# Reordering of the paired attention-score and exponent matmuls on the tensor engine, with half of each row-maximum step issued beside the exponent step

A Trainium2 kernel in raw Bass, reviewed for correctness before it was run.

## The reference

~~~python
import numpy as np
import jax
import jax.numpy as jnp
def _softmax(x, axis=-1):
    return jax.nn.softmax(x, axis=axis)
def _gelu(x):
    return jax.nn.gelu(x, approximate=True)
def _silu(x):
    return jax.nn.silu(x)
def _sigmoid(x):
    return jax.nn.sigmoid(x)
def _layernorm(x, axis=-1, eps=1e-05):
    m = jnp.mean(x, axis=axis, keepdims=True)
    v = jnp.var(x, axis=axis, keepdims=True)
    return (x - m) / jnp.sqrt(v + eps)
def _scatter_add(tgt, idx, src, axis=0):
    return tgt.at[idx].add(src)
def _segment_sum(src, seg, n):
    return jax.ops.segment_sum(src, seg, n)
kernel_name = 'mk_conv_preact_d1_conv_nhwc768_r4_1a7e5a'
def setup_inputs(seed: int=0):
    np.random.seed(seed)
    _w = jnp.asarray
    def _rec_inputs():
        import jax
        import jax.numpy as jnp
        _gk = jax.random.key(seed)
        x = -0.0005963 + 1.001 * jax.random.normal(jax.random.fold_in(_gk, 1), (2, 16, 32, 192), jnp.float32)
        return x
    x = _rec_inputs()
    def _L0_conv_setup():
        import jax, jax.numpy as jnp
        import numpy as np
        D_MODEL = 192
        N_HEADS = 12
        HEAD_DIM = D_MODEL // N_HEADS
        FFN_DIM = 768
        MAX_WAVELENGTH = 10000.0
        ROPE_PERCENT = 0.5
        NORM_EPS = 1e-05
        def _layernorm(x, g, b):
            mu = jnp.mean(x, axis=-1, keepdims=True)
            var = jnp.mean(jnp.square(x - mu), axis=-1, keepdims=True)
            return (x - mu) * jax.lax.rsqrt(var + NORM_EPS) * g + b
        def _apply_p_rope(x, positions):
            half = HEAD_DIM // 2
            rope_angles = int(ROPE_PERCENT * HEAD_DIM) // 2
            fraction = 2.0 * jnp.arange(rope_angles, dtype=jnp.float32) / HEAD_DIM
            timescale = jnp.concatenate([MAX_WAVELENGTH ** fraction, jnp.full((half - rope_angles,), jnp.inf, dtype=jnp.float32)])
            angles = positions[:, None].astype(jnp.float32) / timescale[None, :]
            sin = jnp.sin(angles)[None, None]
            cos = jnp.cos(angles)[None, None]
            x1, x2 = jnp.split(x, 2, axis=-1)
            return jnp.concatenate([x1 * cos - x2 * sin, x2 * cos + x1 * sin], axis=-1)
        def _forward(hidden_state, wq, bq, wk, bk, wv, bv, wo, bo, attn_biases, ln1_g, ln1_b, ln3_g, ln3_b, w1, b1, w2, b2):
            B, C, S, D = hidden_state.shape
            T = C * S
            flat = hidden_state.reshape(B, T, D)
            ni = _layernorm(flat, ln1_g, ln1_b)
            scaling = HEAD_DIM ** (-0.5)
            q = (ni @ wq + bq) * scaling
            k = ni @ wk + bk
            v = ni @ wv + bv
            to_heads = lambda t: t.reshape(B, T, N_HEADS, HEAD_DIM).transpose(0, 2, 1, 3)
            q, k, v = (to_heads(q), to_heads(k), to_heads(v))
            positions = jnp.arange(T)
            k = _apply_p_rope(k, positions)
            q = _apply_p_rope(q, positions)
            scores = jnp.einsum('bhtd,bhsd->bhts', q, k)
            variate_ids = positions // S
            same = (variate_ids[:, None] == variate_ids[None, :]).astype(scores.dtype)
            variate_bias = same[None, :, :] * attn_biases[:, 0][:, None, None] + (1.0 - same[None, :, :]) * attn_biases[:, 1][:, None, None]
            scores = scores + variate_bias[None]
            probs = jax.nn.softmax(scores, axis=-1)
            attn = jnp.einsum('bhts,bhsd->bhtd', probs, v)
            attn = attn.transpose(0, 2, 1, 3).reshape(B, T, D)
            attn = attn @ wo + bo
            flat = flat + attn
            ff_in = _layernorm(flat, ln3_g, ln3_b)
            ff = jax.nn.gelu(ff_in @ w1 + b1, approximate=False) @ w2 + b2
            flat = flat + ff
            return flat.reshape(B, C, S, D)
        key = jax.random.key(seed)
        ks = jax.random.split(key, 12)
        B, C, S = (2, 16, 32)
        init = lambda k, shape: jax.random.normal(k, shape, dtype=jnp.float32) * 0.02
        return {'hidden_state': jax.random.normal(ks[0], (B, C, S, D_MODEL), dtype=jnp.float32), 'wq': init(ks[1], (D_MODEL, D_MODEL)), 'bq': jnp.zeros((D_MODEL,), jnp.float32), 'wk': init(ks[2], (D_MODEL, D_MODEL)), 'bk': jnp.zeros((D_MODEL,), jnp.float32), 'wv': init(ks[3], (D_MODEL, D_MODEL)), 'bv': jnp.zeros((D_MODEL,), jnp.float32), 'wo': init(ks[4], (D_MODEL, D_MODEL)), 'bo': jnp.zeros((D_MODEL,), jnp.float32), 'attn_biases': init(ks[5], (N_HEADS, 2)), 'ln1_g': jnp.ones((D_MODEL,), jnp.float32), 'ln1_b': jnp.zeros((D_MODEL,), jnp.float32), 'ln3_g': jnp.ones((D_MODEL,), jnp.float32), 'ln3_b': jnp.zeros((D_MODEL,), jnp.float32), 'w1': init(ks[6], (D_MODEL, FFN_DIM)), 'b1': jnp.zeros((FFN_DIM,), jnp.float32), 'w2': init(ks[7], (FFN_DIM, D_MODEL)), 'b2': jnp.zeros((D_MODEL,), jnp.float32)}
    _L0_conv_all = _L0_conv_setup()
    _L0_conv_in = {k: v for k, v in _L0_conv_all.items() if k in ('wq', 'bq', 'wk', 'bk', 'wv', 'bv', 'wo', 'bo', 'attn_biases', 'ln1_g', 'ln1_b', 'ln3_g', 'ln3_b', 'w1', 'b1', 'w2', 'b2')}
    del _L0_conv_all
    return {'x': x, 'L0_conv_wq': _L0_conv_in['wq'], 'L0_conv_bq': _L0_conv_in['bq'], 'L0_conv_wk': _L0_conv_in['wk'], 'L0_conv_bk': _L0_conv_in['bk'], 'L0_conv_wv': _L0_conv_in['wv'], 'L0_conv_bv': _L0_conv_in['bv'], 'L0_conv_wo': _L0_conv_in['wo'], 'L0_conv_bo': _L0_conv_in['bo'], 'L0_conv_attn_biases': _L0_conv_in['attn_biases'], 'L0_conv_ln1_g': _L0_conv_in['ln1_g'], 'L0_conv_ln1_b': _L0_conv_in['ln1_b'], 'L0_conv_ln3_g': _L0_conv_in['ln3_g'], 'L0_conv_ln3_b': _L0_conv_in['ln3_b'], 'L0_conv_w1': _L0_conv_in['w1'], 'L0_conv_b1': _L0_conv_in['b1'], 'L0_conv_w2': _L0_conv_in['w2'], 'L0_conv_b2': _L0_conv_in['b2']}
def reference(x, L0_conv_wq, L0_conv_bq, L0_conv_wk, L0_conv_bk, L0_conv_wv, L0_conv_bv, L0_conv_wo, L0_conv_bo, L0_conv_attn_biases, L0_conv_ln1_g, L0_conv_ln1_b, L0_conv_ln3_g, L0_conv_ln3_b, L0_conv_w1, L0_conv_b1, L0_conv_w2, L0_conv_b2):
    import jax
    import jax.numpy as jnp
    def _L0_conv_ref(hidden_state, wq, bq, wk, bk, wv, bv, wo, bo, attn_biases, ln1_g, ln1_b, ln3_g, ln3_b, w1, b1, w2, b2):
        import jax, jax.numpy as jnp
        import numpy as np
        D_MODEL = 192
        N_HEADS = 12
        HEAD_DIM = D_MODEL // N_HEADS
        FFN_DIM = 768
        MAX_WAVELENGTH = 10000.0
        ROPE_PERCENT = 0.5
        NORM_EPS = 1e-05
        def _layernorm(x, g, b):
            mu = jnp.mean(x, axis=-1, keepdims=True)
            var = jnp.mean(jnp.square(x - mu), axis=-1, keepdims=True)
            return (x - mu) * jax.lax.rsqrt(var + NORM_EPS) * g + b
        def _apply_p_rope(x, positions):
            half = HEAD_DIM // 2
            rope_angles = int(ROPE_PERCENT * HEAD_DIM) // 2
            fraction = 2.0 * jnp.arange(rope_angles, dtype=jnp.float32) / HEAD_DIM
            timescale = jnp.concatenate([MAX_WAVELENGTH ** fraction, jnp.full((half - rope_angles,), jnp.inf, dtype=jnp.float32)])
            angles = positions[:, None].astype(jnp.float32) / timescale[None, :]
            sin = jnp.sin(angles)[None, None]
            cos = jnp.cos(angles)[None, None]
            x1, x2 = jnp.split(x, 2, axis=-1)
            return jnp.concatenate([x1 * cos - x2 * sin, x2 * cos + x1 * sin], axis=-1)
        def _forward(hidden_state, wq, bq, wk, bk, wv, bv, wo, bo, attn_biases, ln1_g, ln1_b, ln3_g, ln3_b, w1, b1, w2, b2):
            B, C, S, D = hidden_state.shape
            T = C * S
            flat = hidden_state.reshape(B, T, D)
            ni = _layernorm(flat, ln1_g, ln1_b)
            scaling = HEAD_DIM ** (-0.5)
            q = (ni @ wq + bq) * scaling
            k = ni @ wk + bk
            v = ni @ wv + bv
            to_heads = lambda t: t.reshape(B, T, N_HEADS, HEAD_DIM).transpose(0, 2, 1, 3)
            q, k, v = (to_heads(q), to_heads(k), to_heads(v))
            positions = jnp.arange(T)
            k = _apply_p_rope(k, positions)
            q = _apply_p_rope(q, positions)
            scores = jnp.einsum('bhtd,bhsd->bhts', q, k)
            variate_ids = positions // S
            same = (variate_ids[:, None] == variate_ids[None, :]).astype(scores.dtype)
            variate_bias = same[None, :, :] * attn_biases[:, 0][:, None, None] + (1.0 - same[None, :, :]) * attn_biases[:, 1][:, None, None]
            scores = scores + variate_bias[None]
            probs = jax.nn.softmax(scores, axis=-1)
            attn = jnp.einsum('bhts,bhsd->bhtd', probs, v)
            attn = attn.transpose(0, 2, 1, 3).reshape(B, T, D)
            attn = attn @ wo + bo
            flat = flat + attn
            ff_in = _layernorm(flat, ln3_g, ln3_b)
            ff = jax.nn.gelu(ff_in @ w1 + b1, approximate=False) @ w2 + b2
            flat = flat + ff
            return flat.reshape(B, C, S, D)
        return _forward(hidden_state, wq, bq, wk, bk, wv, bv, wo, bo, attn_biases, ln1_g, ln1_b, ln3_g, ln3_b, w1, b1, w2, b2)
    def _gn(v, G=32, eps=1e-05):
        B_, H_, W_, C_ = v.shape
        g = v.reshape(B_, H_, W_, G, C_ // G)
        m = jnp.mean(g, axis=(1, 2, 4), keepdims=True)
        s = jnp.var(g, axis=(1, 2, 4), keepdims=True)
        return ((g - m) / jnp.sqrt(s + eps)).reshape(v.shape)
    def _ln_c(v, eps=1e-06):
        m = jnp.mean(v, axis=-1, keepdims=True)
        s = jnp.var(v, axis=-1, keepdims=True)
        return (v - m) / jnp.sqrt(s + eps)
    def _ln_t(v, eps=1e-05):
        m = jnp.mean(v, axis=-1, keepdims=True)
        s = jnp.var(v, axis=-1, keepdims=True)
        return (v - m) / jnp.sqrt(s + eps)
    def _to_tokens(v):
        B_, H_, W_, C_ = v.shape
        return v.reshape(B_, H_ * W_, C_)
    def _from_tokens(t, like):
        return t.reshape(like.shape)
    x = x + _L0_conv_ref(_gn(x), L0_conv_wq, L0_conv_bq, L0_conv_wk, L0_conv_bk, L0_conv_wv, L0_conv_bv, L0_conv_wo, L0_conv_bo, L0_conv_attn_biases, L0_conv_ln1_g, L0_conv_ln1_b, L0_conv_ln3_g, L0_conv_ln3_b, L0_conv_w1, L0_conv_b1, L0_conv_w2, L0_conv_b2)
    return x
_drawn_inputs = setup_inputs
def setup_inputs(seed=0):
    import zlib
    import numpy as np
    out = dict(_drawn_inputs(seed))
    spreads = {'L0_conv_bq': (0.0, 0.8),
     'L0_conv_bk': (0.0, 0.8),
     'L0_conv_bv': (0.0, 0.598),
     'L0_conv_bo': (0.0, 0.369),
     'L0_conv_ln1_g': (1.0, 0.6),
     'L0_conv_ln1_b': (0.0, 0.8),
     'L0_conv_ln3_g': (1.0, 0.6),
     'L0_conv_ln3_b': (0.0, 2.0),
     'L0_conv_b1': (0.0, 0.557),
     'L0_conv_b2': (0.0, 0.331)}
    factors = {'L0_conv_wq': 8.0,
     'L0_conv_wk': 8.0,
     'L0_conv_wv': 8.0,
     'L0_conv_wo': 3.995,
     'L0_conv_attn_biases': 42.727}
    for name, (base, spread) in spreads.items():
        noise = np.random.default_rng([zlib.crc32(name.encode()), seed]).standard_normal(out[name].shape)
        drawn = base * np.exp(spread * noise) if base else spread * noise
        out[name] = jnp.asarray(drawn.astype(out[name].dtype))
    for name, factor in factors.items():
        out[name] = (out[name] * factor).astype(out[name].dtype)
    return out
~~~

## The kernel before

This version passed the check below.

Parts that the change does not touch are left out, as marked.

~~~python
import concourse.bass as bass
from concourse import mybir
from contextlib import ExitStack
fp32 = mybir.dt.float32
fp32r = mybir.dt.float32r
int32 = mybir.dt.int32
ALU = mybir.AluOpType
ACT = mybir.ActivationFunctionType
AX = mybir.AxisListType
P = 128
B, C, S, D = 2, 16, 32, 192
T = C * S
NT = T // P
NH, HD = 12, 16
F = 768
NF = F // P
GROUPS, GW = 32, D // 32
GJ = 4
NG = NH // GJ
EPS = 1e-5
KA, KB = P, D - P
DQK = 2 * D
ROW_BIAS, ROWS = 64, 100
HALF = 64
DATA = 3 * HD
NP = NH // 2
VW = 32
COL = {}
# ... lines 29 to 34 left out
NSMALL = _at
NW = 3 * D + D + F
NWS = 3 * D + F
NROW = 2 * D + D + D
NPROB = 8
PER = 2 * NT
STEPS_B = NH * NT // 2
EXP_LAG = 11
WORK_BANKS, EXP_BANKS, MAX_BANKS = (0, 1), (2, 3, 4), (5, 6, 7)
HEAD = (
# ... lines 45 to 54 left out
FILL = (
# ... lines 56 to 63 left out
    (9, ("proj", 1, 0)), (9, ("proj", 1, 1)),
    (11, ("proj", 1, 2)), (12, ("proj", 1, 3)), (12, ("warm", 0, 8)), (13, ("tr_qk", 1, 0)),
    (15, ("tr_qk", 1, 1)), (19, ("tr_qk", 1, 2)),
    (21, ("proj", 1, 4)), (23, ("proj", 1, 5)), (25, ("residual", 0, 0)), (26, ("residual", 1, 0)),
    (32, ("wsplit", 0, 1)), (43, ("tr_attn", 0, 0)), (44, ("tr_attn", 0, 1)),
    (45, ("out", 0, 0)), (47, ("out", 0, 1)), (49, ("stats3", 0, 0)), (49, ("stats3", 0, 1)),
    (49, ("stats3", 0, 2)), (49, ("stats3", 0, 3)), (51, ("z3", 0, 0)), (51, ("low3", 0, 0)),
    (51, ("low3", 0, 1)), (51, ("norm3", 0, 0)), (51, ("z3", 0, 1)), (52, ("z3", 0, 2)),
    (52, ("z3", 0, 3)), (53, ("norm3", 0, 1)),
)
TAIL = (
    ("up", 0, 0), ("tr_o", 1, 2), ("up", 0, 1), ("up", 0, 2), ("tr_attn", 1, 0),
    ("tr_attn", 1, 1), ("up", 0, 3), ("out", 1, 0), ("out", 1, 1), ("up", 0, 4),
    ("stats3", 1, 0), ("stats3", 1, 1), ("stats3", 1, 2), ("stats3", 1, 3), ("z3", 1, 0),
    ("z3", 1, 1), ("up", 0, 5), ("z3", 1, 2), ("z3", 1, 3), ("down", 0, 0),
    ("norm3", 1, 0), ("down", 0, 1), ("norm3", 1, 1), ("up", 1, 0), ("low3", 1, 0),
    ("up", 1, 1), ("up", 1, 2), ("up", 1, 3), ("low3", 1, 1), ("up", 1, 4),
    ("up", 1, 5), ("down", 1, 0), ("down", 1, 1),
)
MAXROW_AT, PV_AT, TR_O_AT = 1, 1, (5, 5, 5, 5, 5)
def schedule():
    slots = {}
    def put(k, *steps):
        slots.setdefault(k, []).extend(steps)
    for k in range(B * STEPS_B):
        b, u = divmod(k, STEPS_B)
        put(k, ("max", b, u))
        if u % PER == PER - 1:
            put(k, ("split", b, u // PER))
            put(k + MAXROW_AT, ("maxrow", b, u // PER))
        put(EXP_LAG + k, ("exp", b, u))
        if u % 2:
            put(EXP_LAG + k + PV_AT, ("pv", b, u // 2))
        if u % PER == PER - 1 and k < B * STEPS_B - 1:
            put(EXP_LAG + k + TR_O_AT[k // PER], ("tr_o", b, u // PER))
    for k, step in FILL:
        put(k, step)
    return [(k, step) for k in sorted(slots) for step in slots[k]]
SLOTS = schedule()
MIDDLE = [step for _, step in SLOTS]
STEPS = [*HEAD, *MIDDLE, *TAIL]
GROUP_LIST = [(b, g) for b in range(B) for g in range(NG)]
FILLING = ("direct", "wbias", "gn", "norm1", "norm3", "proj", "tr_qk", "stack", "maxrow", "pv", "tr_o", "tr_attn", "out",
           "up", "down")
def banks():
    bank, turn, before, last, given = {}, {}, {}, {}, {}
    free, n = tuple(range(8)), 0
    after_max = STEPS.index(("max", B - 1, STEPS_B - 1))
    for at, step in enumerate(STEPS):
        kind, b, i = step
        if step == MIDDLE[0]:
            free = WORK_BANKS + EXP_BANKS
            given |= {k: last.get(k) for k in MAX_BANKS}
        elif step == ("exp", 0, 0):
            free = WORK_BANKS
            given |= {k: last.get(k) for k in EXP_BANKS}
        elif at == after_max + 1:
            free = free + MAX_BANKS
        elif step == TAIL[0]:
            free = tuple(range(8))
        if kind not in FILLING:
            continue
        if kind == "pv" and i % NT:
            for table in (bank, turn):
                table[step] = table[(kind, b, i - 1)]
            continue
        if kind == "pv":
            group = NG * b + i // NT
            k = WORK_BANKS[group % 2]
            free = WORK_BANKS[(group + 1) % 2:][:1] + tuple(f for f in free if f not in WORK_BANKS)
        else:
            k = free[n % len(free)]
            n += 1
        bank[step] = k
        before[step] = last.get(k)
        turn[step] = turn[last[k]] + 1 if k in last else 1
        last[k] = step
    return bank, turn, before, given, set(STEPS[after_max:])
BANK, TURN, BEFORE, GIVEN, AFTER_MAX = banks()
LATER = {"act": {"proj": 1, "norm1": 1, "tr_qk": 1, "maxrow": 0, "pv": 0, "tr_attn": 1, "norm3": 1, "stack": 1},
         "dve": {"tr_qk": 1, "low1": 1, "low3": 2, "tr_o": 1, "out": 1}}
SLOT_OF = {step: k for k, step in SLOTS}
NEXT = {before: step for step, before in BEFORE.items()}
def order(engine):
    def at(slot_step):
        slot, step = slot_step
        product = (step[0].replace("low", "norm"), *step[1:])
        limit = SLOT_OF.get(NEXT.get(product), slot + 5)
        later = LATER[engine].get(step[0], 0) + (step[0] == "proj" and step[2] >= NT)
        return max(slot, min(slot + later, limit))
    return [*HEAD, *(step for _, step in sorted(SLOTS, key=at)), *TAIL]
NTH = {}
for _s in STEPS:
    NTH[_s] = 1 + sum(1 for t in NTH if t[0] == _s[0])
for _s in STEPS:
    if _s[0] == "tr_qk":
        NTH[_s] += 1
    if _s[0] == "pv":
        NTH[_s] = NG * _s[1] + _s[2] // NT + 1
def build(nc, x, small, wa, wb, w2, rows, keyrows, table, out):
    ctx = ExitStack()
    with ctx:
        def sb(name, shape, dt=fp32):
            return ctx.enter_context(nc.sbuf_tensor(name, shape, dt))
        def sem(name):
            return ctx.enter_context(nc.semaphore(name))
        def view(ap, *dims):
            return bass.AP(tensor=ap.tensor, offset=ap.offset, ap=[list(ap.ap[0]), *[list(d) for d in dims]])
        x_sb = sb("x_sb", [P, B, NT, D])
        y_sb = sb("y_sb", [P, B, NT, D])
# ... lines 174 to 195 left out
        qk_l = sb("qk_l", [P, 3, T], fp32r)
        q_st = sb("q_st", [P, B, NP, T], fp32r)
        k_st = sb("k_st", [P, B, NP, T], fp32r)
        probs = sb("probs", [P, NPROB, T])
        negmax = sb("negmax", [P, NT, GJ])
        negmax_p = sb("negmax_p", [P, NT, 2, HALF], fp32r)
        q_max = sb("q_max", [P, 2, T], fp32r)
        k_one = sb("k_one", [P, 2, P], fp32r)
        ident_r = sb("ident_r", [P, P], fp32r)
        base_r = q_st[:, B - 1, NP - 1, :]
        o_sb = base_sb
        b1_sb = sb("b1_sb", [P, NF])
# ... lines 208 to 231 left out
        ps = [ctx.enter_context(nc.psum_tensor(f"bank{i}", [P, T], fp32))[:, :] for i in range(8)]
        scr = nc.dram_tensor("qk_scratch", (B, NG, 2 * GJ, 4 * HD, T), fp32, kind="Internal").ap()
# ... lines 234 to 266 left out
        scr_ok = [sem(f"scr_ok{c}") for c in range(3)]
        st_ok = [sem(f"st_ok{g}") for g in range(NG)]
        st_const = [sem(f"st_const{b}") for b in range(B)]
        bias_rows = [sem(f"bias_rows{b}") for b in range(B)]
# ... lines 271 to 276 left out
        coef_ok = sem("coef_ok")
        max_filled = sem("max_filled")
        max_ok = sem("max_ok")
        split_ok = sem("split_ok")
# ... lines 281 to 317 left out
        def col(name, rows_=slice(None)):
            return small_sb[rows_, COL[name][0]:COL[name][1]]
        def work(step):
            return ps[BANK[step]]
        WRITES = 64
        def halves(i):
            return slice(HALF * i, HALF * (i + 1))
        FIRST = (P, 0)
        ROPES = ([(0, 0), (0, 1), (0, 2), (1, 3)], [(0, 3), (1, 0), (1, 1), (1, 2)])
        def rope(eng, e, b, n):
            times = ROPES[e].index((b, n))
            before = ROPES[e][times - 1] if times else None
            eng.wait_ge(proj_ok, (NT + 2) * b + n + 1)
            first = FIRST[b] // HD
            heads = 2 * NH - first
            low, high = qk_sb[:, n, first:, 0:4], qk_sb[:, n, first:, 8:12]
            both = view(qk_sb[:, n, first], [HD, heads], [HD // 2, 2], [1, 4])
            own, partner = rot[:, e, 0, first:], rot[:, e, 1, first:]
            at = slice(4 * n, 4 * n + 4)
            if before:
# ... lines 338 to 346 left out
        def wait_stacks(eng, b, p):
            g = p // 2
            if b == 0 and g == 0:
                eng.wait_ge(stacked_q, p + 1)
                eng.wait_ge(stacked_k, p + 1)
                return
            eng.wait_ge(st_ok[g], 64 * (b + (g > 0)))
            eng.wait_ge(st_const[b], 32)
            if b:
                eng.wait_ge(bias_rows[b], 32)
        def wait_pv(eng, i):
            g, t = divmod(i // GJ, NT)
            if t == NT - 1:
                wait_filled(eng, ("pv", g // NG, NT * (g % NG) + t))
            else:
                eng.wait_ge(pv_used, (NT - 1) * g + t + 1)
        PIECES = ((0, 3 * D, 0, col("g1")), (4 * D, 4 * D + F, 3 * D, col("g3")))
# ... lines 364 to 371 left out
        def _(sp):
# ... lines 373 to 386 left out
            sp.dma_start(w2_sb[:], w2).then_inc(w2_in, 16)
            def constant_rows(b, first):
                for i in range(2):
                    rows_ = slice(HALF * i + DATA, HALF * (i + 1))
# ... lines 391 to 403 left out
            for step in STEPS:
                kind, b, n = step
                if kind == "tr_qk" and (b or n):
                    if b and n == 0:
# ... lines 408 to 410 left out
                        for i in range(2):
                            rows_ = slice(HALF * i + DATA, HALF * (i + 1))
                            sp.dma_start(k_st[rows_, 1].bitcast(fp32), k_st[rows_, 0].bitcast(fp32)).then_inc(bias_rows[1], 16)
                    blocks = scr[b, n].rearrange("h (k r) t -> h k r t", k=4)
                    sp.wait_ge(h_ok, NG * b + n + 1)
                    for k in (1, 2):
                        sp.dma_start(blocks[:, k], qk_h[:, n, :].bitcast(fp32)).then_inc(scr_ok[n], 16)
                    sp.wait_ge(l_ok, NG * b + n + 1)
                    for k in range(2):
                        sp.dma_start(blocks[GJ * k:GJ * (k + 1), 3 * k], qk_l[halves(k), n, :].bitcast(fp32)).then_inc(scr_ok[n], 16)
                    load_group(b, n)
                if kind == "down":
# ... lines 423 to 426 left out
        def _(pool):
# ... lines 428 to 447 left out
            def selections():
# ... lines 449 to 451 left out
                for n in range(GJ):
                    jj, is_k = divmod(n, 2)
                    for part, at, times in ((0, HD * (1 - is_k), 2), (1, 2 * HD * is_k, 1)):
                        dst = view(sel[part][:, P * n + at:], [HALF, 2], [HD, times], [1, HD])
                        src = view(col("ident")[:, HALF * is_k + 2 * HD * jj:], [HD, 2], [0, times], [1, HD])
                        pool.tensor_copy(dst, src).then_inc(sel_ok, 1)
            def constants():
# ... lines 459 to 461 left out
                pool.wait_ge(pairs_ok, 1)
                for jj in range(2):
                    pool.tensor_scalar(k_one[:, jj, :], col("ident"), 0.0, pair_rows[:, jj:jj + 1], ALU.mult, ALU.add)\
                        .then_inc(one_ok, 1)
            def bias_rows_of_keys():
                pool.wait_ge(coef_ok, 1)
                for p in range(2, NP):
                    pool.tensor_scalar(k_st[:, 0, p, :], base_sb[:], coef[:, 1, p:p + 1], coef[:, 3, p:p + 1],
                                       ALU.mult, ALU.add).then_inc(bias_rows[0], 1)
            rstds = 0
# ... lines 472 to 479 left out
            for step in STEPS:
# ... lines 481 to 494 left out
                if step == ("scale", 1, 0):
                    bias_rows_of_keys()
                if kind == "proj" and (b, n) in ROPES[1]:
                    rope(pool, 1, b, n)
                if kind in ("stats1", "stats3") and n == NT - 1:
                    pool.wait_ge(stats_ok, b + 1 + (B if kind == "stats3" else 0))
                    rsqrt(rstd[:], mv[:, :, 1], NT)
# ... lines 502 to 506 left out
                if kind == "residual":
# ... lines 508 to 515 left out
                    pool.tensor_tensor(y_sb[:, b], y_sb[:, b], bor, ALU.add).then_inc(ybo_ok, 1)
                if kind == "z3" and n == 0:
                    pool.wait_ge(flat_ok, 2 * b + 2)
                    pool.wait_ge(xb2_ok, b + 1)
                    pool.tensor_tensor(x_sb[:, b], flat, x_sb[:, b], ALU.add).then_inc(res_ok, 1)
        @block.scalar
        def _(act):
# ... lines 523 to 530 left out
            act.activation(sq[:, 0:1], mean_w[:, 0:1], ACT.Sqrt).then_inc(std_ok, 1)
            exps = 0
            for step in order("act"):
                kind, b, n = step
# ... lines 535 to 564 left out
                if kind in ("norm1", "norm3"):
# ... lines 566 to 571 left out
                    act.activation(dst[0:m, :], work(step)[0:m, :], ACT.Copy)\
                       .then_inc(n1h_ok if kind == "norm1" else n3h_ok, 1)
                if kind == "z1" and b == 1:
                    if n == 0:
                        act.wait_ge(shift_ok, 2)
# ... lines 577 to 592 left out
                if kind == "tr_qk":
                    wait_filled(act, step)
                    if b and n:
                        act.wait_ge(scr_ok[n], WRITES)
                    elif b:
                        wait_filled(act, ("stack", 0, GJ - 1))
                    act.activation(qk_h[:, n, :], work(step), ACT.Copy, scale=col("qscale")).then_inc(h_ok, 1)
                if kind == "stack" and n % 2:
                    wait_filled(act, step)
                    act.wait_ge(coef_ok, 1)
                    act.activation(k_st[:, 0, n // 2, :], work(step), ACT.Identity, bias=coef[:, 3, n // 2:n // 2 + 1],
                                   scale=coef[:, 1, n // 2:n // 2 + 1]).then_inc(stacked_k, 1)
                if kind == "maxrow":
                    wait_filled(act, step)
                    if NTH[step] > 2:
                        act.wait_ge(exp_filled, GJ * NT * (NTH[step] - 2))
                    act.activation(q_max[:, (NTH[step] - 1) % 2, :], work(step), ACT.Copy).then_inc(mrow_ok, 1)
                if kind == "exp":
                    for _ in range(2):
                        if exps >= NPROB:
                            wait_pv(act, exps - NPROB)
                        act.wait_ge(exp_filled, exps + 1)
                        act.activation(probs[:, exps % NPROB, :], ps[EXP_BANKS[exps % len(EXP_BANKS)]], ACT.Exp)\
                           .then_inc(exp_ok, 1)
                        exps += 1
                if kind == "pv" and n % NT == NT - 1:
                    wait_filled(act, step)
                    if NTH[step] > 1:
# ... lines 621 to 634 left out
                if kind == "up":
                    wait_filled(act, step)
                    act.wait_ge(wbias_ok, 4)
                    act.activation(hid_sb[:, b, n, :], work(step), ACT.Gelu, bias=b1_sb[:, n:n + 1]).then_inc(hid_ok, 1)
        @block.tensor
        def _(pe):
            ident = col("ident")
            def turn(step, src, m, ok=None, count=0):
                for t in range(NT):
                    if ok is rope_ok:
                        pe.wait_ge(rope_ok[t], count + 1)
                    elif ok is not None:
                        pe.wait_ge(ok, count + t + 1)
                    mm = pe.transpose(work(step)[0:m, P * t:P * (t + 1)], src(t), ident)
                return mm
            def contract(dst, left, right, more=False):
                pairs = ((0, 0), (0, 1), (1, 0), (2, 2), (2, 3))
                for k, (i, j) in enumerate(pairs):
                    mm = pe.matmul(dst, left(i), right(j), start=(k == 0), stop=(k == len(pairs) - 1 and not more))
                return mm
            def weights(lo, hi):
                return lambda j: (wa_h, wa_l, wb_h, wb_l)[j][:, lo:hi]
            def tile(t):
                return slice(P * t, P * (t + 1))
            pe.wait_ge(const_ok, 1)
            maxs = exps = 0
            taken_back = []
            def wait_max_bank(i=0):
                bank = MAX_BANKS[(maxs + i) % len(MAX_BANKS)]
                if maxs + i >= len(MAX_BANKS):
                    pe.wait_ge(max_ok, maxs + i + 1 - len(MAX_BANKS))
                elif GIVEN[bank]:
                    wait_read(pe, GIVEN[bank])
            def wait_exp_bank(i):
                bank = EXP_BANKS[(exps + i) % len(EXP_BANKS)]
                if exps + i >= len(EXP_BANKS):
                    pe.wait_ge(exp_ok, exps + i + 1 - len(EXP_BANKS))
                elif GIVEN[bank]:
                    wait_read(pe, GIVEN[bank])
            for at, step in enumerate(STEPS):
                kind, b, n = step
                if kind in FILLING:
                    if BEFORE.get(step):
                        wait_read(pe, BEFORE[step])
                    if step in AFTER_MAX and BANK[step] in EXP_BANKS + MAX_BANKS and not BANK[step] in taken_back:
                        taken_back.append(BANK[step])
                        pe.wait_ge(exp_ok if BANK[step] in EXP_BANKS else max_ok, NT * NH * B)
                    w = work(step)
                if kind == "warm":
                    following = next((s for s in HEAD[at:] if s in BANK), None)
                    if following is None:
                        wait_max_bank()
                        bank = MAX_BANKS[maxs % len(MAX_BANKS)]
                    else:
                        if BEFORE[following]:
                            wait_read(pe, BEFORE[following])
                        bank = BANK[following]
                    pe.matmul(ps[bank][:, 0:2 * P], mean_w[:], view(mean_w[:], [0, 2], [1, P]), start=True, stop=True)
                if kind == "wbias":
                    pe.wait_ge(small_in, 16)
                    pe.wait_ge(wa_in, 16)
                    pe.wait_ge(wb_in, 32)
                    if n in (0, 3):
                        if n == 3:
                            pe.wait_ge(wbias_ok, NTH[("wbias", 0, 1)])
                        shifts = (col("c1"), bv_sb)[n == 3]
                        lo, hi = ((0, DQK), (3 * D, 4 * D))[n == 3]
                        for c, (wt, m) in enumerate(((wa_sb, KA), (wb_sb, KB))):
                            mm = pe.matmul(w[:, 0:hi - lo], view(shifts[0:m, c:c + 1], [0, P]), wt[0:m, lo:hi],
                                           start=(c == 0), stop=(c == 1))
                    else:
                        shifts = col(("c1", "c3")[n == 2])
                        parts = ((DQK, KA), (DQK + KA, KB)) if n == 1 else [(4 * D + P * j, P) for j in range(NF)]
                        for j, (lo, width) in enumerate(parts):
                            for c, (wt, m) in enumerate(((wa_sb, KA), (wb_sb, KB))):
                                mm = pe.matmul(w[0:width, j:j + 1], wt[0:m, lo:lo + width], shifts[0:m, c:c + 1],
                                               start=(c == 0), stop=(c == 1))
                if kind == "gn":
                    for k in range(2):
# ... lines 714 to 720 left out
                if kind == "direct":
# ... lines 722 to 724 left out
                        pe.wait_ge(bias_ok, 1)
                        pe.wait_ge(const_ok, 2)
                    else:
                        pe.wait_ge(swap_ok, 10)
                    left = weights(0, P) if n == 0 else lambda j: swapped[j]
                    for k, (i, j) in enumerate(((0, 0), (1, 0), (0, 1), (2, 2), (3, 2))):
                        pe.matmul(w, left(i), n1[j][:], start=(k == 0), stop=False)
                    mm = pe.matmul(w, (bias_p[:, 0:P], bias_s[:])[n], view(share[:, 0:1], [0, T]), start=False, stop=True)
                if kind == "proj":
                    if n == 0:
                        pe.wait_ge(n1l_ok, 2 * b + 2)
                        pe.wait_ge(wl_ok[0], 2)
                        pe.wait_ge(bias_ok, 1)
                        pe.wait_ge(const_ok, 2)
                    if n < NT:
                        lo = FIRST[b]
                        contract(w[:, lo:DQK], lambda i: n1[i][:, tile(n)], weights(lo, DQK), more=True)
                        mm = pe.matmul(w[:, lo:DQK], share[:], bias_p[:, lo:], start=False, stop=True)
                    else:
                        for k in range(2):
                            mm = contract(w[:, D * k:D * (k + 1)], lambda i: n1[i][:, tile(2 * (n - NT) + k)],
                                          weights(DQK, 3 * D))
                if kind == "stack":
                    if n == 0:
                        pe.wait_ge(sel_ok, 2 + 2 * GJ)
                        pe.wait_ge(ident_ok, 1)
                        pe.wait_ge(base_ok, 1)
                        pe.wait_ge(l_ok, 1)
                    pe.matmul(w, sel[0][:, P * n:P * (n + 1)], qk_h[:, 0, :], start=True, stop=False)
                    pe.matmul(w, sel[1][:, P * n:P * (n + 1)], qk_l[:, 0, :], start=False, stop=False)
                    mm = pe.matmul(w, ident_r[:], base_r, start=False, stop=True)
                if kind == "tr_qk":
                    mm = turn(step, lambda t: view(qk_sb[:, t, 2 * GJ * n, :], [1, P]), P, rope_ok, b)
                if kind == "maxrow":
                    pe.wait_ge(split_ok, NTH[step])
                    pe.wait_ge(ident_ok, 1)
                    for t in range(NT):
                        mm = pe.matmul(w[:, tile(t)], negmax_p[:, t].rearrange("p a j -> p (a j)"), ident_r[:],
                                       start=True, stop=True)
                if kind == "max":
                    p, t = divmod(n, NT)
                    if t == 0:
                        wait_stacks(pe, b, p)
                    for i in range(2):
                        wait_max_bank(i)
                    for i in range(2):
                        pe.matmul(ps[MAX_BANKS[(maxs + i) % len(MAX_BANKS)]], q_st[halves(i), b, p, tile(t)],
                                  k_st[halves(i), b, p, :], start=True, stop=True).then_inc(max_filled, 1)
                    maxs += 2
                if kind == "exp":
                    g, t, jj = n // PER, n % PER // 2, n % 2
                    p = 2 * g + jj
                    if n % PER == 0:
                        pe.wait_ge(mrow_ok, NG * b + g + 1)
                        pe.wait_ge(one_ok, 2)
                    for i in range(2):
                        wait_exp_bank(i)
                    pair = [ps[EXP_BANKS[(exps + i) % len(EXP_BANKS)]] for i in range(2)]
                    for i in range(2):
                        pe.matmul(pair[i], k_st[halves(i), b, p, tile(t)], q_st[halves(i), b, p, :], start=True, stop=False)
                    for i in range(2):
                        pe.matmul(pair[i], k_one[halves(i), jj, :], q_max[halves(i), (NG * b + g) % 2, :],
                                  start=False, stop=True).then_inc(exp_filled, 1)
                    exps += 2
                if kind == "pv":
                    g, t = divmod(n, NT)
                    first = NH * NT * b + GJ * n
                    if n == 0:
                        pe.wait_ge(proj_ok, (NT + 2) * (b + 1))
                    pe.wait_ge(exp_ok, first + GJ)
                    for j in range(GJ):
                        mm = pe.matmul(w[VW * j:VW * (j + 1), :], v_sb[:, b, t, GJ * g + j, :],
                                       probs[:, (first + j) % NPROB, :], start=(t == 0), stop=(t == NT - 1),
                                       tile_position=(0, VW * j))
                if kind == "tr_o":
                    pe.wait_ge(o_ok, NTH[step])
                    mm = turn(step, lambda t: o_sb[:, tile(t)], P)
                if kind == "tr_attn":
                    if n == 0:
                        pe.wait_ge(attn_ok, NG * (b + 1))
                    lo, hi = ((0, KA), (KA, D))[n]
                    mm = turn(step, lambda t: attn[:, t, lo:hi], hi - lo)
                if kind == "out":
                    if n == 0:
                        pe.wait_ge(at_ok, 2 * (b + 1))
                    for k in range(2):
                        pe.matmul(w[:, D * k:D * (k + 1)], at_a[:, tile(2 * n + k)], wa_sb[:, 3 * D:4 * D],
                                  start=True, stop=False)
                        mm = pe.matmul(w[:, D * k:D * (k + 1)], at_b[:, tile(2 * n + k)], wb_sb[0:KB, 3 * D:4 * D],
                                       start=False, stop=True)
                if kind == "up":
                    if n == 0:
                        pe.wait_ge(n3l_ok, 2 * (b + 1))
                        pe.wait_ge(wl_ok[1], 2)
                    lo = 3 * D + P * n
                    pairs = ((0, 0), (1, 0), (0, 1), (2, 2), (3, 2))
                    for k, (i, j) in enumerate(pairs):
                        mm = pe.matmul(w, weights(lo, lo + P)(i), n3[j][:], start=(k == 0), stop=(k == len(pairs) - 1))
                if kind == "down":
                    pe.wait_ge(w2_in, 16)
                    for k in range(2):
                        for f in range(NF):
                            if n == 0 and k == 0:
                                pe.wait_ge(hid_ok, NF * b + f + 1)
                            mm = pe.matmul(w[:, D * k:D * (k + 1)], hid_sb[:, b, f, tile(2 * n + k)], w2_sb[:, f, :],
                                           start=(f == 0), stop=(f == NF - 1))
                if kind == "pv" and n % NT < NT - 1:
                    mm.then_inc(pv_used, 1)
                elif kind in FILLING:
                    mm.then_inc(filled[BANK[step]], 1)
        @block.vector
        def _(dve):
# ... lines 837 to 859 left out
            def coefficients():
                dve.wait_ge(small_in, 16)
                dve.tensor_reduce(pair_rows[:], view(col("ident"), [2, 2], [HALF, 2], [1, 2]), AX.XY, ALU.add).then_inc(pairs_ok, 1)
                dve.wait_ge(key_in, 32)
                link(dve.tensor_reduce(is_bias[:, 0:1], base_sb[:], AX.X, ALU.max))
                dve.tensor_scalar(is_bias[:, 1:2], is_bias[:, 0:1], -1.0, 1.0, ALU.mult, ALU.add).then_inc(dve_chain, 1)
                links[0] += 1
                for i in range(2):
                    dve.tensor_tensor(coef[halves(i), 2, :], col("ab0", halves(i))[:, i::2], col("ab1", halves(i))[:, i::2],
                                      ALU.subtract).then_inc(dve_chain, 1)
                    links[0] += 1
# ... lines 871 to 874 left out
                dve.tensor_tensor(coef[:, 3, :], coef[:, 2, :], coef[:, 0, :], ALU.subtract).then_inc(coef_ok, 1)
            maxs = 0
            for step in order("dve"):
                kind, b, n = step
                if kind == "sum" and n == 0:
                    if b:
                        wait_filled(dve, ("gn", 0, 1))
                    sum_groups(x_sb[:, b], [(x_in[2 if b else k], 16) for k in range(2)])
                if kind == "centre":
                    wait_filled(dve, ("gn", b, 0))
                    for k in range(2):
                        dve.tensor_tensor(y_sb[:, b, 2 * k:2 * k + 2],
                                          view(x_sb[:, b, 2 * k], [D, 2], [GW, GROUPS], [1, GW]),
                                          view(work(("gn", b, 0)), [0, 2], [1, GROUPS], [0, GW]), ALU.subtract)\
                           .then_inc(centred, 1)
                if kind == "sum" and n == 1:
                    wait_filled(dve, ("gn", b, 0))
                    sum_groups(squares[:], [(squared, 2 * b + k + 1) for k in range(2)])
# ... lines 893 to 911 left out
                if kind == "wbias":
                    wait_filled(dve, step)
                if kind == "wbias" and n == 0:
                    dve.wait_ge(rows_in, 16)
                    half_rows = rows_sb[0:64, 0:DQK]
# ... lines 917 to 921 left out
                    coefficients()
                if kind == "wbias" and n == 1:
                    link(dve.tensor_tensor(bv_sb[:, 0:1], col("bv")[:, 0:1], work(step)[:, 0:1], ALU.add))
                    dve.tensor_tensor(bv_sb[0:KB, 1:2], col("bv", slice(0, KB))[:, 1:2], work(step)[0:KB, 1:2], ALU.add)\
                       .then_inc(wbias_ok, 1)
                if kind == "wbias" and n == 2:
                    dve.tensor_tensor(b1_sb[:], col("b1"), work(step)[:, 0:NF], ALU.add).then_inc(wbias_ok, 1)
                if kind == "wbias" and n == 3:
                    dve.tensor_tensor(rows_sb[:, DQK:3 * D], rows_sb[:, DQK:3 * D], work(step)[:, 0:D], ALU.add)\
                       .then_inc(wbias_ok, 1)
                if kind in ("low1", "low3"):
# ... lines 933 to 940 left out
                    ins.then_inc(n1l_ok if kind == "low1" else n3l_ok, 1)
                if kind == "z1" and b == 0:
                    normed(y_sb[:, b], n, 1)
                if kind == "stats3":
# ... lines 945 to 958 left out
                if kind == "parts":
                    dve.wait_ge(h_ok, 1)
                    dve.scalar_tensor_tensor(out=qk_l[:, 0, :], in0=turned, scalar=col("qscale"),
                                             in1=qk_h[:, 0, :].bitcast(fp32), op0=ALU.mult, op1=ALU.subtract)\
                       .then_inc(l_ok, 1)
                if kind == "proj" and (b, n) in ROPES[0]:
                    rope(dve, 0, b, n)
                if kind == "tr_qk":
                    dve.wait_ge(h_ok, NG * b + n + 1)
                    if b and n:
                        dve.wait_ge(scr_ok[n], WRITES)
                    elif b:
                        wait_filled(dve, ("stack", 0, GJ - 1))
                    dve.scalar_tensor_tensor(out=qk_l[:, n, :], in0=work(step), scalar=col("qscale"),
                                             in1=qk_h[:, n, :].bitcast(fp32), op0=ALU.mult, op1=ALU.subtract)\
                       .then_inc(l_ok, 1)
                if kind == "stack" and n % 2 == 0:
                    wait_filled(dve, step)
                    dve.tensor_copy(q_st[:, 0, n // 2, :], work(step)).then_inc(stacked_q, 1)
                if kind == "max":
                    p, t = divmod(n, NT)
                    if n % PER == 0 and maxs:
                        dve.wait_ge(split_ok, NG * b + p // 2)
                    for i in range(2):
                        j = 2 * (p % 2) + i
                        maxs += 1
                        dve.wait_ge(max_filled, maxs)
                        dve.tensor_reduce(negmax[:, t, j:j + 1], ps[MAX_BANKS[(maxs - 1) % len(MAX_BANKS)]], AX.X, ALU.max,
                                          negate=True).then_inc(max_ok, 1)
                if kind == "split":
                    dve.wait_ge(max_ok, maxs)
                    dve.wait_ge(neg_ok, 1)
                    if NTH[step] > 1:
# ... lines 992 to 996 left out
                if kind == "tr_o":
                    wait_filled(dve, step)
                    if n == 0:
                        wait_filled(dve, ("tr_attn", 0, 1) if b else ("tr_qk", 1, NG - 1))
                    if NTH[step] > 1:
                        dve.wait_ge(attn_ok, NTH[step] - 1)
# ... lines 1003 to 1006 left out
                if kind == "out":
                    wait_filled(dve, step)
                    dve.wait_ge(ybo_ok, b + 1)
                    if b and n == 0:
                        dve.wait_ge(res_ok, b)
                    dve.tensor_tensor(flat[:, 2 * n:2 * n + 2, :], view(work(step), [D, 2], [1, D]),
# ... lines 1013 to 1020 left out
def kernel(**inputs):
# ... lines 1022 to 1026 left out
    def chunks(v):
        a = np.zeros((P, 2), f)
        a[:, 0] = v[:KA]
        a[:, 1] = np.tile(v[KA:], 2)
        return a
    fraction = f(2.0) * np.arange(4, dtype=f) / f(HD)
    angles = np.arange(T, dtype=f)[:, None] / (f(10000.0) ** fraction).astype(f)[None, :]
# ... lines 1034 to 1044 left out
    def turns(q, k):
        both = np.stack([a.reshape(-1, NG, GJ * HD) for a in (q, k)], axis=2)
        return both.reshape(*q.shape[:-1], 2 * D)
    w = np.concatenate([turns(p["wq"], p["wk"]), p["wv"], p["wo"], p["w1"]], axis=1)
    onehot = (np.arange(C)[:, None] == np.arange(T)[None, :] // S).astype(f)
# ... lines 1050 to 1061 left out
    arrays["table"] = np.concatenate([cos_t, sin_t], axis=1)
    nc = bacc.Bacc("TRN2", target_bir_lowering=False, num_devices=1)
    arrays = {f"in_{k}": np.ascontiguousarray(v) for k, v in arrays.items()}
    args = [nc.dram_tensor(k, v.shape, fp32, kind="ExternalInput").ap() for k, v in arrays.items()]
    out = nc.dram_tensor("out_0", (B, C, S, D), fp32, kind="ExternalOutput").ap()
# ... lines 1067 to 1069 left out
~~~

## The change

The change reorders the attention matmuls, which alternate between the two 64-row halves of the PE array, so that weight loads can run under the matmul in flight. An exponent step now does half 1 before half 0. From slot 11 on, the two score products of a row-maximum step are separated, and one of them is issued directly after the exponent matmuls of the same slot. Because the two heads of a pair now land in `probs` in swapped order, the value product reads `probs` with index `j ^ 1`.

~~~diff
--- before.py
+++ after.py
@@ -99,8 +99,10 @@
     for k, step in FILL:
         put(k, step)
     return [(k, step) for k in sorted(slots) for step in slots[k]]
 SLOTS = schedule()
+MAX_WITH = {divmod(k - EXP_LAG, STEPS_B): divmod(k, STEPS_B) for k in range(EXP_LAG, B * STEPS_B)}
+SPLIT = set(MAX_WITH.values())
 MIDDLE = [step for _, step in SLOTS]
 STEPS = [*HEAD, *MIDDLE, *TAIL]
 GROUP_LIST = [(b, g) for b in range(B) for g in range(NG)]
 FILLING = ("direct", "wbias", "gn", "norm1", "norm3", "proj", "tr_qk", "stack", "maxrow", "pv", "tr_o", "tr_attn", "out",
@@ -670,8 +672,17 @@
                 if exps + i >= len(EXP_BANKS):
                     pe.wait_ge(exp_ok, exps + i + 1 - len(EXP_BANKS))
                 elif GIVEN[bank]:
                     wait_read(pe, GIVEN[bank])
+            def exp_bank(i):
+                return ps[EXP_BANKS[(exps + i) % len(EXP_BANKS)]]
+            def score_max(b, n, i):
+                nonlocal maxs
+                p, t = divmod(n, NT)
+                wait_max_bank()
+                pe.matmul(ps[MAX_BANKS[maxs % len(MAX_BANKS)]], q_st[halves(i), b, p, tile(t)],
+                          k_st[halves(i), b, p, :], start=True, stop=True).then_inc(max_filled, 1)
+                maxs += 1
             for at, step in enumerate(STEPS):
                 kind, b, n = step
                 if kind in FILLING:
                     if BEFORE.get(step):
@@ -760,42 +771,38 @@
                     pe.wait_ge(ident_ok, 1)
                     for t in range(NT):
                         mm = pe.matmul(w[:, tile(t)], negmax_p[:, t].rearrange("p a j -> p (a j)"), ident_r[:],
                                        start=True, stop=True)
+                if kind == "max" and n % NT == 0:
+                    wait_stacks(pe, b, n // NT)
                 if kind == "max":
-                    p, t = divmod(n, NT)
-                    if t == 0:
-                        wait_stacks(pe, b, p)
-                    for i in range(2):
-                        wait_max_bank(i)
-                    for i in range(2):
-                        pe.matmul(ps[MAX_BANKS[(maxs + i) % len(MAX_BANKS)]], q_st[halves(i), b, p, tile(t)],
-                                  k_st[halves(i), b, p, :], start=True, stop=True).then_inc(max_filled, 1)
-                    maxs += 2
+                    score_max(b, n, 0)
+                    if (b, n) not in SPLIT:
+                        score_max(b, n, 1)
                 if kind == "exp":
                     g, t, jj = n // PER, n % PER // 2, n % 2
                     p = 2 * g + jj
                     if n % PER == 0:
                         pe.wait_ge(mrow_ok, NG * b + g + 1)
                         pe.wait_ge(one_ok, 2)
-                    for i in range(2):
-                        wait_exp_bank(i)
-                    pair = [ps[EXP_BANKS[(exps + i) % len(EXP_BANKS)]] for i in range(2)]
-                    for i in range(2):
-                        pe.matmul(pair[i], k_st[halves(i), b, p, tile(t)], q_st[halves(i), b, p, :], start=True, stop=False)
-                    for i in range(2):
-                        pe.matmul(pair[i], k_one[halves(i), jj, :], q_max[halves(i), (NG * b + g) % 2, :],
+                    for i in (1, 0):
+                        wait_exp_bank(1 - i)
+                        pe.matmul(exp_bank(1 - i), k_st[halves(i), b, p, tile(t)], q_st[halves(i), b, p, :], start=True, stop=False)
+                    for i in (1, 0):
+                        pe.matmul(exp_bank(1 - i), k_one[halves(i), jj, :], q_max[halves(i), (NG * b + g) % 2, :],
                                   start=False, stop=True).then_inc(exp_filled, 1)
                     exps += 2
+                    if (b, n) in MAX_WITH:
+                        score_max(*MAX_WITH[b, n], 1)
                 if kind == "pv":
                     g, t = divmod(n, NT)
                     first = NH * NT * b + GJ * n
                     if n == 0:
                         pe.wait_ge(proj_ok, (NT + 2) * (b + 1))
                     pe.wait_ge(exp_ok, first + GJ)
                     for j in range(GJ):
                         mm = pe.matmul(w[VW * j:VW * (j + 1), :], v_sb[:, b, t, GJ * g + j, :],
-                                       probs[:, (first + j) % NPROB, :], start=(t == 0), stop=(t == NT - 1),
+                                       probs[:, (first + (j ^ 1)) % NPROB, :], start=(t == 0), stop=(t == NT - 1),
                                        tile_position=(0, VW * j))
                 if kind == "tr_o":
                     pe.wait_ge(o_ok, NTH[step])
                     mm = turn(step, lambda t: o_sb[:, tile(t)], P)
~~~

## The check

The check is the build for the chip, then a run in the instruction-level simulator with its race detector on. The run must end, and the outputs must be finite and agree with the reference within bounds. The ways it can end:

A. it passes
B. a data race: two accesses to the same memory (SBUF, PSUM or DRAM) that nothing orders, a PSUM bank conflict among them
C. a semaphore race: a wait that different increments can meet, or an increment or clear that is not ordered with a wait and can change what the wait sees
D. deadlock or hang: instructions wait on each other for ever, whether the build finds the cycle, the simulator stops, or the run times out
E. NaN or inf turns up in an output or on the way
F. wrong values: finite, but they differ from the reference by more than the check allows
G. a read of memory that was never written or still holds another tile's data, or an access out of bounds
H. the build refuses the kernel: no space, an operand or instruction that the hardware rules do not allow, or a check of the builder such as low-precision accumulation
I. the chip stops the program with an error

## The review, before the run

**Order of steps within a slot.** Everything depends on which comes first in slot K, `exp` or `max`. `schedule()` walks k upward. `put(EXP_LAG + k, ("exp", b, u))` fills slot K during iteration K-11, while `put(k, ("max", b, u))` fills it during iteration K. `put` extends a list, so the order is `pv, exp, maxrow, max, split`. The exponent step therefore precedes the maximum step with which `MAX_WITH` pairs it. For every split step PE issues `score_max(..., 1)` first and `score_max(b, n, 0)` later. The rest of the code fits the opposite order.

**q_st / k_st against the stack loads (least trusted place).** The only guard is `if kind == "max" and n % NT == 0: wait_stacks(pe, b, n // NT)`. It now runs after the half-1 product of the same step.
- Slots 0, 4 and 8 (p = 0, 1, 2) are not split, so their wait still comes first.
- Slot 12 (p = 3) is group 1, whose `st_ok[1] >= 64` was already met at slot 8.
- Slot 16 is ("max", 0, 16): p = 4, t = 0, group 2. In `exp (0, 5)` PE calls `score_max(0, 16, 1)`, which reads `q_st[64:128, 0, 4, 0:128]` and `k_st[64:128, 0, 4, :]`. PE has waited only on `st_ok[1]`; `st_ok[2] >= 64` comes later, at the `max` step.
- The writers are the DMAs of `load_group(0, 2)`. None of PE's earlier waits that are shown (`mrow_ok`, `rope_ok`, `max_ok`, `exp_ok`, bank reads) descends from their completion. `scr_ok` covers the writes to the scratch, not the loads back.
- Slots 24, 32 and 40 repeat this for batch 1. At slot 24 the waits on `st_const[1]` and `bias_rows[1]` are late as well.

The loads have probably landed by slot 16, since batch 1's transposes lead their use by 11 to 21 slots. Values may therefore be right, but the accesses are unordered and the race detector should report them. If a load of `q_st` were late, never-written memory would be read instead.

**Row maxima land in the wrong column.** DVE still takes products in order i = 0, 1 with `j = 2 * (p % 2) + i`. From step 11 on PE fills half 1 first, so `negmax` of the two heads is exchanged. Softmax does not depend on the shift. Estimated score spread is about 14, so maxima of two heads differ by some tens, below the fp32 exp limit near 88. This is wrong but perhaps harmless.

**Checked and safe.**
- MAX banks: each `score_max` waits `max_ok >= maxs + 1 - 3` before filling its bank. At slot 16 that is 30, the end of step 14, so there is no cycle with DVE. The total stays 96, which matches `NT * NH * B`.
- EXP banks: `exp_bank(1 - i)` with i = 1, 0 visits index 0 and then 1, and `exp_filled` rises in that order. ACT reads the same sequence. Each accumulation pair stays in one bank with start first and stop second.
- `probs`: position 2·jj + i' holds head 1 - i', so `first + (j ^ 1)` is correct. `exp_ok >= first + GJ` covers all four tiles. Reuse through `wait_pv` works on whole groups of four, so the exchange does not matter.
- `k_one` and `q_max` use the same half as `k_st` and `q_st`.
- `q_max` reuse still depends on the count of `exp_filled`, which is unchanged.
- `nonlocal maxs` binds to the enclosing PE function, and `MAX_WITH` and `SPLIT` cover slots 11 to 47 one to one, so every product is issued exactly once.
- Shapes and dtypes of the matmuls are those of the passing version.

**Chances.** A 6%, B 74%, C 2%, D 2%, E 4%, F 7%, G 4%, H 1%, I 0%.

Forecast: B

## The result

The version failed with a data race.

~~~text
RaceCondition: Single-core race (core 0)
READ(k_st) without proper synchronization with prior op WRITE(k_st) that updates st_ok2 to 64, but this READ only waited on st_ok2 >= 0. The prior op is SDMA packets on HWDGE queue of SP (qSPDynamicHW) engines 0,1,2,3,4,5,6,7,8,9,10,11,12,13,14,15 (#28 on engine 0).
Prior Instruction I-90 :  SP DMACopy out=[dt.float32@k_st_set+395264:[[6144, 48], [512, 2], [1, 512]]] in=[dt.float32@qk_scratch_set+696320:[[512, 48], [65536, 2], [1, 512]]] queue=qSPDynamicHW mode=Copy oob_is_err=True cce_op=AluOpType.bypass single_packet=False ant_dge_precooked=True  update:S[st_ok2]+=16
Current Instruction I-1174 :  PE Matmult wait:S[max_ok]>=30 out=[dt.float32@bank7_set:[[512, 128], [1, 512]]] in=[dt.float32r@k_st_set+395264:[[6144, 64], [1, 512]], dt.float32r@q_st_set+395264:[[6144, 64], [1, 128]]] start_tensor_calc=True stop_tensor_calc=True tile_size=(64, 128) tile_position=(64, 0)  update:S[max_filled]++1
~~~

## The repair

A later version passed the same check. Against the failing version:

~~~diff
--- before.py
+++ after.py
@@ -80,24 +80,27 @@
     ("up", 1, 1), ("up", 1, 2), ("up", 1, 3), ("low3", 1, 1), ("up", 1, 4),
     ("up", 1, 5), ("down", 1, 0), ("down", 1, 1),
 )
 MAXROW_AT, PV_AT, TR_O_AT = 1, 1, (5, 5, 5, 5, 5)
 def schedule():
     slots = {}
     def put(k, *steps):
         slots.setdefault(k, []).extend(steps)
     for k in range(B * STEPS_B):
+        put(k, ("max", *divmod(k, STEPS_B)))
+    for k in range(B * STEPS_B):
         b, u = divmod(k, STEPS_B)
-        put(k, ("max", b, u))
+        put(EXP_LAG + k, ("exp", b, u))
+    for k in range(B * STEPS_B):
+        b, u = divmod(k, STEPS_B)
         if u % PER == PER - 1:
             put(k, ("split", b, u // PER))
             put(k + MAXROW_AT, ("maxrow", b, u // PER))
-        put(EXP_LAG + k, ("exp", b, u))
         if u % 2:
             put(EXP_LAG + k + PV_AT, ("pv", b, u // 2))
         if u % PER == PER - 1 and k < B * STEPS_B - 1:
             put(EXP_LAG + k + TR_O_AT[k // PER], ("tr_o", b, u // PER))
     for k, step in FILL:
         put(k, step)
     return [(k, step) for k in sorted(slots) for step in slots[k]]
 SLOTS = schedule()
 MAX_WITH = {divmod(k - EXP_LAG, STEPS_B): divmod(k, STEPS_B) for k in range(EXP_LAG, B * STEPS_B)}
~~~

## Which parts matter

Each of these was run through the same check:

- only the part of the repair at lines 94 to 94 (from `put(EXP_LAG + k, ("exp", b, u))`) of the failing version: deadlocked ("DeadlockException: Deadlock detected! / simulate(): machine quiescent with 26 timeline(s) still parked — deadlock: /   core 0 I-1589: parked on SemWait { wait: SyncWait { sync_type: semaphore, id: 164, ant_name: Some("max_filled"), wait_mode: sem_ge_imm, wait_value: Some(25), wait_reg: None }, receive_overhead_ns: 7 }")

## Why

**Order in a slot.** `put` extends a list while k rises. Slot K therefore receives `exp` from iteration K-11, by `put(EXP_LAG + k, ("exp", b, u))`, before it receives `max` from iteration K, by `put(k, ("max", b, u))`. The old code did not mind, because each `max` step issued both its products itself, after the `wait_stacks` of its pair. The change made `exp` issue the half-1 product: `score_max(*MAX_WITH[b, n], 1)`. The guard stayed at the later `max` step: `if kind == "max" and n % NT == 0:`.

**The count.** Slot 16 holds ("exp", 0, 5), and `MAX_WITH` maps (0, 5) to (0, 16): p = 4, t = 0, the first step of group 2. Steps 0 to 15 issued 32 products, so `maxs` is 32 and `wait_max_bank` asks for `max_ok` >= 32 + 1 - 3 = 30. The message prints that wait. A row of `k_st` has 2·6·512 = 6144 elements, and 395264 = 64·6144 + 4·512: half 1, batch 0, p = 4. The prior write starts at the same offset, covers 48 partitions and two pairs, and brings `st_ok2` to 64. PE had waited for `st_ok2 >= 0`, that is, not at all. Its wait for 64 comes later in its program, at ("max", 0, 16).

Slots 0, 4 and 8 are not split and still wait first. Slot 12 belongs to group 1, whose wait was passed at slot 8. Slot 16 is the first exposed one. By the code slots 24, 32 and 40 have the same fault; the run stopped before showing them.

**The repair.** It puts all `max` steps into the slots first and the `exp` steps next. In each shared slot PE now runs `wait_stacks` (where `n % NT == 0`), half 0, the exponent matmuls and half 1, in that order. This cures the race, since the reads at slots 16, 24, 32 and 40 now follow the wait for their loads. It also restores the order 0, 1 that DVE expects in `j = 2 * (p % 2) + i`. In the failing version half 1 came first from step 11 on, which exchanged the two heads' entries in `negmax`. Whether that alone would have failed the comparison is not settled.

By reading, placing `max` first is what the race needs. The own loop for `exp` also moves `exp` ahead of `tr_o` and `pv`, and the race has no use for that. Moving only `max` was not run.

**The part that was run.** Removing line 94 alone leaves no `exp` step in the schedule. This was a half-edit that dropped the step, so it says nothing against the explanation. By the code, steps 0 to 10 give 22 products, and 11 and 12 give one each, making 24. In slot 13 `("pv", 0, 0)` precedes `max`; PE can get no further there than `pe.wait_ge(exp_ok, first + GJ)`, with no activation to raise the count. DVE, at the first product of ("max", 0, 12), waits for `max_filled` 25, as printed. PE's own wait is not printed.

Calling `wait_stacks` inside `score_max` would by reading also order the accesses, but would leave the exchanged `negmax` columns. Not run.

## On a chip

The hazard is real there: the Trainium skill (DMA: Bandwidth & Descriptors) says that only the full semaphore count shows the data has landed, and nothing else shown orders this read after the load. By the code the premature product feeds only the row maximum, a softmax shift, so a late load would do harm only through a non-finite or badly mis-scaled shift. Whether the load would ever be late on a chip is not shown.

## The review in hindsight

The review was right, and the deciding step was the first one: working out which iteration fills a slot first, so that `exp` precedes the `max` it is paired with. It then separated the guarded slots 0, 4, 8 and 12 from slot 16. It named ("max", 0, 16), the missing `st_ok[2] >= 64` and the bank wait of 30, all of which the message bears out.

One step is weak: "The loads have probably landed by slot 16, since batch 1's transposes lead their use by 11 to 21 slots." Slot 16 uses batch 0's group 2, whose transpose is not among the printed lines, so batch 1's lead proves nothing about it. The estimate of a score spread of about 14 is likewise given without working. The finding of the unordered read rests on neither.

## What to carry to other kernels

When an instruction moves from one step of a static schedule into another, check that the wait guarding its operands moves with it or still comes before it. Derive the order of the two steps inside a slot from the loop that fills the slot. Test the first step of every new buffer group separately, since earlier steps may be covered by a wait already passed. Where a consumer counts products by position, check also that the new issue order still matches its indices.
